# A hand-synchronised transformer block: pre-norm linear attention, then a top-1 mixture of 16 experts with a shared MLP, on all five engines

A Trainium2 kernel in raw Bass, reviewed for correctness before it was run.

## The reference

~~~python
import numpy as np
import jax
import jax.numpy as jnp
def _softmax(x, axis=-1):
    return jax.nn.softmax(x, axis=axis)
def _gelu(x):
    return jax.nn.gelu(x, approximate=True)
def _silu(x):
    return jax.nn.silu(x)
def _sigmoid(x):
    return jax.nn.sigmoid(x)
def _layernorm(x, axis=-1, eps=1e-05):
    m = jnp.mean(x, axis=axis, keepdims=True)
    v = jnp.var(x, axis=axis, keepdims=True)
    return (x - m) / jnp.sqrt(v + eps)
def _scatter_add(tgt, idx, src, axis=0):
    return tgt.at[idx].add(src)
def _segment_sum(src, seg, n):
    return jax.ops.segment_sum(src, seg, n)
kernel_name = 'mk_seq_preln_d1_jaxref_r8_cb44a8'
def setup_inputs(seed: int=0):
    np.random.seed(seed)
    _w = jnp.asarray
    def _L0_attn_setup():
        import jax, jax.numpy as jnp
        import numpy as np
        FEATS = 128
        HEAD = 16
        HEAD_DIM = FEATS // HEAD
        EPS = 1e-12
        def _l2norm(t):
            n = jnp.sqrt(jnp.sum(t * t, axis=-1, keepdims=True))
            return t / jnp.maximum(n, EPS)
        key = jax.random.key(seed)
        ks = jax.random.split(key, 10)
        s = 0.02
        inp = {'x': jax.random.normal(ks[0], (4, 256, FEATS), dtype=jnp.float32), 'Wq': jax.random.normal(ks[1], (FEATS, FEATS), dtype=jnp.float32) * s, 'bq': jnp.zeros((FEATS,), dtype=jnp.float32), 'Wk': jax.random.normal(ks[2], (FEATS, FEATS), dtype=jnp.float32) * s, 'bk': jnp.zeros((FEATS,), dtype=jnp.float32), 'Wv': jax.random.normal(ks[3], (FEATS, FEATS), dtype=jnp.float32) * s, 'bv': jnp.zeros((FEATS,), dtype=jnp.float32), 'Wo': jax.random.normal(ks[4], (FEATS, FEATS), dtype=jnp.float32) * s, 'bo': jnp.zeros((FEATS,), dtype=jnp.float32), 'm': jnp.full((HEAD,), 0.5, dtype=jnp.float32)}
        return inp
    _L0_attn_in = _L0_attn_setup()
    def _L0_ffn_setup():
        import jax, jax.numpy as jnp
        import numpy as np
        B, S, H = (2, 256, 128)
        N, F, SF, K = (16, 128, 512, 1)
        key = jax.random.key(seed)
        ks = jax.random.split(key, 7)
        std = 0.02
        return {'hidden_states': jax.random.normal(ks[0], (B, S, H), dtype=jnp.float32), 'router_w': jax.random.normal(ks[1], (N, H), dtype=jnp.float32) * std, 'gate_up_proj': jax.random.normal(ks[2], (N, H, 2 * F), dtype=jnp.float32) * std, 'down_proj': jax.random.normal(ks[3], (N, F, H), dtype=jnp.float32) * std, 'shared_gate_w': jax.random.normal(ks[4], (SF, H), dtype=jnp.float32) * std, 'shared_up_w': jax.random.normal(ks[5], (SF, H), dtype=jnp.float32) * std, 'shared_down_w': jax.random.normal(ks[6], (H, SF), dtype=jnp.float32) * std}
    _L0_ffn_in = _L0_ffn_setup()
    _d = {'L0_attn_x': _L0_attn_in['x'], 'L0_attn_Wq': _L0_attn_in['Wq'], 'L0_attn_bq': _L0_attn_in['bq'], 'L0_attn_Wk': _L0_attn_in['Wk'], 'L0_attn_bk': _L0_attn_in['bk'], 'L0_attn_Wv': _L0_attn_in['Wv'], 'L0_attn_bv': _L0_attn_in['bv'], 'L0_attn_Wo': _L0_attn_in['Wo'], 'L0_attn_bo': _L0_attn_in['bo'], 'L0_attn_m': _L0_attn_in['m'], 'L0_ffn_router_w': _L0_ffn_in['router_w'], 'L0_ffn_gate_up_proj': _L0_ffn_in['gate_up_proj'], 'L0_ffn_down_proj': _L0_ffn_in['down_proj'], 'L0_ffn_shared_gate_w': _L0_ffn_in['shared_gate_w'], 'L0_ffn_shared_up_w': _L0_ffn_in['shared_up_w'], 'L0_ffn_shared_down_w': _L0_ffn_in['shared_down_w']}
    _x0 = _d['L0_attn_x']
    _d['L0_attn_x'] = jax.random.normal(jax.random.fold_in(jax.random.key(seed), 1), (4, 1024, 128), dtype=_x0.dtype)
    del _x0
    return _d
def reference(L0_attn_x, L0_attn_Wq, L0_attn_bq, L0_attn_Wk, L0_attn_bk, L0_attn_Wv, L0_attn_bv, L0_attn_Wo, L0_attn_bo, L0_attn_m, L0_ffn_router_w, L0_ffn_gate_up_proj, L0_ffn_down_proj, L0_ffn_shared_gate_w, L0_ffn_shared_up_w, L0_ffn_shared_down_w):
    def _L0_attn_ref(x, Wq, bq, Wk, bk, Wv, bv, Wo, bo, m):
        import jax, jax.numpy as jnp
        import numpy as np
        FEATS = 128
        HEAD = 16
        HEAD_DIM = FEATS // HEAD
        EPS = 1e-12
        def _l2norm(t):
            n = jnp.sqrt(jnp.sum(t * t, axis=-1, keepdims=True))
            return t / jnp.maximum(n, EPS)
        b, n, f = x.shape
        def proj(W, bias):
            y = x @ W + bias
            return y.reshape(b, n, HEAD, HEAD_DIM).transpose(0, 2, 1, 3)
        q = _l2norm(proj(Wq, bq))
        k = _l2norm(proj(Wk, bk))
        v = proj(Wv, bv)
        sim = jnp.einsum('bhid,bhjd->bhij', q, k)
        sigma_m = jax.nn.sigmoid(m).reshape(1, HEAD, 1, 1)
        scaling = jnp.asarray(n, dtype=x.dtype) ** sigma_m
        attn = sim / scaling
        out = jnp.einsum('bhij,bhjd->bhid', attn, v)
        out = out.transpose(0, 2, 1, 3).reshape(b, n, f)
        return out @ Wo + bo
    def _L0_ffn_ref(hidden_states, router_w, gate_up_proj, down_proj, shared_gate_w, shared_up_w, shared_down_w):
        import jax, jax.numpy as jnp
        import numpy as np
        B, S, H = (2, 256, 128)
        N, F, SF, K = (16, 128, 512, 1)
        b, s, h = hidden_states.shape
        hidden = hidden_states.reshape(-1, h)
        t = hidden.shape[0]
        logits = hidden @ router_w.T
        top_vals, top_idx = jax.lax.top_k(logits, K)
        scores = jnp.full_like(logits, -jnp.inf)
        scores = scores.at[jnp.arange(t)[:, None], top_idx].set(top_vals)
        scores = jax.nn.sigmoid(scores.astype(jnp.float32)).astype(hidden.dtype)
        routed_in = hidden[None, :, :] * scores.T[:, :, None]
        gate_up = jnp.einsum('nth,nhf->ntf', routed_in, gate_up_proj)
        gate, up = jnp.split(gate_up, 2, axis=-1)
        routed_out = jnp.einsum('ntf,nfh->nth', up * jax.nn.silu(gate), down_proj)
        expert_sum = routed_out.sum(axis=0)
        shared = jax.nn.silu(hidden @ shared_gate_w.T) * (hidden @ shared_up_w.T) @ shared_down_w.T
        return (shared + expert_sum).reshape(b, s, h)
    x = L0_attn_x
    x = x + _L0_attn_ref(_layernorm(x, axis=-1), L0_attn_Wq, L0_attn_bq, L0_attn_Wk, L0_attn_bk, L0_attn_Wv, L0_attn_bv, L0_attn_Wo, L0_attn_bo, L0_attn_m)
    x = x + _L0_ffn_ref(_layernorm(x, axis=-1), L0_ffn_router_w, L0_ffn_gate_up_proj, L0_ffn_down_proj, L0_ffn_shared_gate_w, L0_ffn_shared_up_w, L0_ffn_shared_down_w)
    return x
_drawn_inputs = setup_inputs
def setup_inputs(seed=0):
    import zlib
    import numpy as np
    out = dict(_drawn_inputs(seed))
    spreads = {'L0_attn_bq': (0.0, 0.392),
     'L0_attn_bk': (0.0, 0.1),
     'L0_attn_bv': (0.0, 0.1),
     'L0_attn_bo': (0.0, 0.1),
     'L0_attn_m': (0.5, 0.6)}
    factors = {'L0_ffn_router_w': 8.0,
     'L0_ffn_gate_up_proj': 8.0,
     'L0_ffn_down_proj': 8.0,
     'L0_ffn_shared_gate_w': 4.85,
     'L0_ffn_shared_up_w': 4.812,
     'L0_ffn_shared_down_w': 4.825}
    for name, (base, spread) in spreads.items():
        noise = np.random.default_rng([zlib.crc32(name.encode()), seed]).standard_normal(out[name].shape)
        drawn = base * np.exp(spread * noise) if base else spread * noise
        out[name] = jnp.asarray(drawn.astype(out[name].dtype))
    for name, factor in factors.items():
        out[name] = (out[name] * factor).astype(out[name].dtype)
    return out
~~~

## The kernel

A first version; none has passed the check yet.

The kernel computes the whole block in fp32 with explicit semaphores. Attention has no softmax, so it is folded per batch into V^T·K, masked to head blocks and multiplied into Wo. Tokens are routed by one-hot counts and prefix sums into 48 zeroed slot tiles. A four-stage pipeline over 12 groups of four tiles then runs each tile with its own expert's weights, addressed by a register. The shared MLP runs in two pieces around the experts, and the results are gathered back and added to the residual.

~~~python
from contextlib import ExitStack
import numpy as np
import concourse.bass as bass
from concourse import mybir
ALU = mybir.AluOpType
ACT = mybir.ActivationFunctionType
AX = mybir.AxisListType
F32 = mybir.dt.float32
I32 = mybir.dt.int32
P = 128
def build_block(nc, x, Wq, bq, Wk, bk, Wv, bv, Wo, bo, m, router_w, gate_up, down, shared_gate, shared_up,
                shared_down, out):
    B, S, D = x.shape
    HEADS = m.shape[0]
    HD = D // HEADS
    E, _, F2 = gate_up.shape
    F = F2 // 2
    SF = shared_gate.shape[0]
    T = B * S
    NT = T // P
    TB = S // P
    Q = 4
    NQ = NT // Q
    QB = TB // Q
    KC = SF // P
    NG = -(-(NT + E - 1) // Q)
    SLOT_TILES = NG * Q
    SLOTS = SLOT_TILES * P
    QKV = 3 * D
    WE = F2 + D
    EPS = 1e-5
    C1 = 5
    assert D == P and F == P and QB == 2 and NG == 12 and KC == 4
    x_slots = nc.dram_tensor("x_slots", (SLOTS, D), F32, kind="Internal").ap()
    y_slots = nc.dram_tensor("y_slots", (SLOTS, D), F32, kind="Internal").ap()
    x_rows = x.rearrange("b (j p) d -> p (b j) d", p=P)
    out_rows = out.rearrange("b (j p) d -> p (b j) d", p=P)
    with ExitStack() as ctx:
        def sb(name, shape, dt=F32):
            return ctx.enter_context(nc.sbuf_tensor(name, shape, dt))
        def sem(name):
            return ctx.enter_context(nc.semaphore(name))
        xres = sb("xres", [P, NT, D])
        xn = sb("xn", [P, NT, D])
        hT = sb("hT", [P, T])
        gath = sb("gath", [P, NT, D])
        qkv = sb("qkv", [P, 2, TB, QKV])
        sq = sb("sq", [P, 2, Q, 2 * D])
        xnT = sb("xnT", [P, 2, Q * P])
        qT = sb("qT", [P, 2, Q * P])
        st1 = sb("st1", [P, NT, 6])
        mv1 = sb("mv1", [P, NT, 2])
        rs1 = sb("rs1", [P, NT])
        st2 = sb("st2", [P, NT, 6])
        mv2 = sb("mv2", [P, NT, 2])
        rs2 = sb("rs2", [P, NT])
        ss = sb("ss", [P, 2, TB, 2 * HEADS])
        rn = sb("rn", [P, 2, TB, 2 * HEADS])
        vkm = sb("vkm", [P, 2, D])
        wb = sb("wb", [P, 2, D])
        w_qkv = sb("w_qkv", [P, QKV])
        b_qkv = sb("b_qkv", [P, QKV])
        w_o = sb("w_o", [P, D])
        b_o = sb("b_o", [P, D])
        m_col = sb("m_col", [P, 1])
        m_tmp = sb("m_tmp", [P, 4])
        head_mask = sb("head_mask", [P, D])
        ident = sb("ident", [P, P])
        before = sb("before", [P, P])
        ones = sb("ones", [P, P])
        eps_col = sb("eps_col", [P, 1])
        zero_col = sb("zero_col", [P, 1])
        rw_in = sb("rw_in", [E, D])
        rwT = sb("rwT", [P, E])
        sg_in = sb("sg_in", [P, KC, D])
        su_in = sb("su_in", [P, KC, D])
        sd_in = sb("sd_in", [P, SF])
        sgT = sb("sgT", [P, SF])
        suT = sb("suT", [P, SF])
        sdT = sb("sdT", [P, KC, D])
        w_e = sb("w_e", [P, E, WE])
        rank_key = sb("rank_key", [P, NT, E])
        run_mask = sb("run_mask", [P, E, NT])
        top = sb("top", [P, NT])
        score = sb("score", [P, NT])
        key = sb("key", [P, NT, E])
        ktop = sb("ktop", [P, NT])
        hot = sb("hot", [P, E, NT])
        run = sb("run", [P, E, NT])
        cnt = sb("cnt", [P, E])
        tot = sb("tot", [P, E])
        tot_i = sb("tot_i", [P, E], I32)
        til_i = sb("til_i", [P, E], I32)
        til = sb("til", [P, E])
        til_end = sb("til_end", [P, E])
        base = sb("base", [P, E])
        pos_f = sb("pos_f", [P, NT])
        pos = sb("pos", [P, NT], I32)
        tile_no = sb("tile_no", [1, SLOT_TILES, E])
        past = sb("past", [1, SLOT_TILES, E])
        eid_f = sb("eid_f", [1, SLOT_TILES])
        eid = sb("eid", [1, SLOT_TILES], I32)
        sg_act = sb("sg_act", [P, 2, 512])
        s_act = sb("s_act", [P, 2, 512])
        yT = sb("yT", [P, 512])
        xg = sb("xg", [P, 2, Q, D])
        xgT = sb("xgT", [P, 2, Q * P])
        eg_act = sb("eg_act", [P, 2, Q, F])
        e_act = sb("e_act", [P, 2, Q, F])
        e_actT = sb("e_actT", [P, 2, Q * P])
        yg = sb("yg", [P, 2, Q, D])
        bank = [ctx.enter_context(nc.psum_tensor(f"bank{i}", [P, 512], F32)) for i in range(4)]
        pair = ctx.enter_context(nc.psum_tensor("quad_banks", [P, 4, 512], F32))
        ps_xT, ps_qy, ps_vk, ps_log = bank
        ps_yT, ps_y = bank[0], bank[1]
        ps_gT, ps_aT, ps_yg = bank[0], bank[1], bank[2]
        setup_bank = bank[3]
        ld_x0, ld_x, ld_wa, ld_ws, ld_we = sem("ld_x0"), sem("ld_x"), sem("ld_wa"), sem("ld_ws"), sem("ld_we")
        k_id, k_pool = sem("k_id"), sem("k_pool")
        z_done, zero_st = sem("z_done"), sem("zero_st")
        dch = sem("dch")
        ach = sem("ach")
        m_step = sem("m_step")
        var1, std1, rstd1, xn_rdy, xb_rdy = sem("var1"), sem("std1"), sem("rstd1"), sem("xn_rdy"), sem("xb_rdy")
        xT_mm, xT_sb = sem("xT_mm"), sem("xT_sb")
        qkv_mm, qkv_sb, sq_done, ss_done = sem("qkv_mm"), sem("qkv_sb"), sem("sq_done"), sem("ss_done")
        ssum, nrm, rn_rdy = sem("ssum"), sem("nrm"), sem("rn_rdy")
        v_rdy, q_rdy = sem("v_rdy"), sem("q_rdy")
        vk_mm, vkm_rdy, wb_mm, wb_rdy = sem("vk_mm"), sem("vkm_rdy"), sem("wb_mm"), sem("wb_rdy")
        qT_mm, qT_sb, y_mm, x1_rdy = sem("qT_mm"), sem("qT_sb"), sem("y_mm"), sem("x1_rdy")
        var2, std2, rstd2, h_rdy = sem("var2"), sem("std2"), sem("rstd2"), sem("h_rdy")
        su_mm, su_cp, log_mm = sem("su_mm"), sem("su_cp"), sem("log_mm")
        top_rdy, score_rdy, hs_rdy, cnt_rdy, cnt_mm, pos_rdy, eid_rdy = (
            sem("top_rdy"), sem("score_rdy"), sem("hs_rdy"), sem("cnt_rdy"), sem("cnt_mm"), sem("pos_rdy"),
            sem("eid_rdy"))
        scat = sem("scat")
        s_gu_mm, s_silu, s_act_rdy, s_dn_mm, s_dn_end = (
            sem("s_gu_mm"), sem("s_silu"), sem("s_act_rdy"), sem("s_dn_mm"), sem("s_dn_end"))
        yT_sb, yT_mm, sh_add = sem("yT_sb"), sem("yT_mm"), sem("sh_add")
        xg_ld = [sem("xg_ld0"), sem("xg_ld1")]
        gT_mm, gT_sb, e_gu_mm, e_silu, e_act_rdy = (
            sem("gT_mm"), sem("gT_sb"), sem("e_gu_mm"), sem("e_silu"), sem("e_act_rdy"))
        aT_mm, aT_sb, e_dn_mm, yg_rdy = sem("aT_mm"), sem("aT_sb"), sem("e_dn_mm"), sem("yg_rdy")
        yg_st = [sem("yg_st0"), sem("yg_st1")]
        gat = [sem(f"gat{c}") for c in range(NQ)]
        fin, out_st = sem("fin"), sem("out_st")
        block = ctx.enter_context(nc.Block())
        def tiles(c):
            return range(Q * c, Q * c + Q)
        def gate_up_banks(par):
            return pair[:, 2 * par:2 * par + 2, :].rearrange("p a (b n) -> p (a b) n", b=2)
        def over_groups(step, eng):
            step(0, 0, (0,))
            step(0, 1, (1, 0))
            step(1, 0, (2, 1, 0))
            step(1, 1)
            with eng.Fori(2, NG // 2) as i:
                step(i, 0)
                step(i, 1)
            step(NG // 2, 0, (3, 2, 1))
            step(NG // 2, 1, (3, 2))
            step(NG // 2 + 1, 0, (3,))
        @block.sync
        def _(sp):
            sp.dma_start(xres[:, 0:TB, :], x_rows[:, 0:TB, :]).then_inc(ld_x0, 16)
            for b in range(1, B):
                sp.dma_start(xres[:, b * TB:(b + 1) * TB, :], x_rows[:, b * TB:(b + 1) * TB, :]).then_inc(ld_x, 16)
            sp.dma_start(sg_in[:], shared_gate.rearrange("(k f) h -> f k h", f=P)).then_inc(ld_ws, 16)
            sp.dma_start(su_in[:], shared_up.rearrange("(k f) h -> f k h", f=P)).then_inc(ld_ws, 16)
            sp.dma_start(sd_in[:], shared_down).then_inc(ld_ws, 16)
            sp.dma_start(rw_in[:], router_w).then_inc(ld_ws, 16)
            sp.wait_ge(z_done, 1)
            rows = x_slots.rearrange("(p r) d -> p (r d)", p=P)
            zeros = gath[:, 0:SLOT_TILES // 4, :].rearrange("p j d -> p (j d)")
            for i in range(4):
                sp.dma_start(rows[:, i * zeros.shape[1]:(i + 1) * zeros.shape[1]], zeros).then_inc(zero_st, 16)
            sp.dma_start(w_e[:, :, 0:F2], gate_up.rearrange("e h f -> h e f")).then_inc(ld_we, 16)
            sp.dma_start(w_e[:, :, F2:WE], down.rearrange("e f h -> f e h")).then_inc(ld_we, 16)
            def slots(dram, g):
                return dram[bass.ds(g * (Q * P), Q * P), :].rearrange("(j p) d -> p j d", p=P)
            def load_group(g, par):
                sp.dma_start(xg[:, par], slots(x_slots, g)).then_inc(xg_ld[par], 16)
            def experts(i, par, stages=(3, 2, 1, 0)):
                g = i * 2 + par
                if 3 in stages:
                    sp.wait_ge(yg_rdy, g - 2)
                    sp.dma_start(slots(y_slots, g - 3), yg[:, (par - 3) % 2]).then_inc(yg_st[(par - 3) % 2], 16)
                if 0 in stages:
                    if not (isinstance(i, int) and g < 2):
                        sp.wait_ge(gT_mm, g - 1)
                    load_group(g, par)
            sp.wait_ge(scat, 16 * NT)
            over_groups(experts, sp)
            for c in range(NQ):
                sp.wait_ge(fin, c + 1)
                sp.dma_start(out_rows[:, Q * c:Q * c + Q, :], gath[:, Q * c:Q * c + Q, :]).then_inc(out_st, 16)
            sp.wait_ge(out_st, 16 * NQ)
        @block.gpsimd
        def _(pool):
            g = nc.gpsimd
            g.memset(ident[:], 0.0)
            g.memset(before[:], 1.0)
            g.memset(ones[:], 1.0)
            g.memset(head_mask[:], 1.0)
            g.memset(run_mask[:], 1.0)
            g.memset(eps_col[:], EPS)
            g.memset(zero_col[:], 0.0)
            g.memset(gath[:, 0:SLOT_TILES // 4, :], 0.0).then_inc(z_done, 1)
            pool.wait_ge(z_done, 1)
            g.affine_select(out=ident[:], in_=ident[:], compare_op=ALU.not_equal, fill=1.0, base=0,
                            pattern=[[-1, P]], channel_multiplier=1).then_inc(k_id, 1)
            g.affine_select(out=before[:], in_=before[:], compare_op=ALU.is_gt, fill=0.0, base=0,
                            pattern=[[1, P]], channel_multiplier=-1)
            g.affine_select(out=head_mask[:], in_=head_mask[:], compare_op=ALU.is_ge, fill=0.0, base=0,
                            pattern=[[-HD, HEADS], [0, HD]], channel_multiplier=1).then_inc(k_pool, 1)
            g.affine_select(out=run_mask[:], in_=run_mask[:], compare_op=ALU.not_equal, fill=0.0, base=0,
                            pattern=[[0, E], [1, NT]], channel_multiplier=0)
            g.iota(rank_key[:], pattern=[[0, NT], [-1, E]], base=E, channel_multiplier=0,
                   allow_small_or_imprecise_dtypes=True)
            g.iota(tile_no[:], pattern=[[1, SLOT_TILES], [0, E]], base=0, channel_multiplier=0,
                   allow_small_or_imprecise_dtypes=True)
            pool.wait_ge(k_pool, 1)
            g.affine_select(out=head_mask[:], in_=head_mask[:], compare_op=ALU.is_ge, fill=0.0, base=HD - 1,
                            pattern=[[HD, HEADS], [0, HD]], channel_multiplier=-1).then_inc(k_pool, 1)
            def norm(dst, src, mv, rs, t):
                return g.tensor_scalar(dst[:, t, :], src[:, t, :], mv[:, t, 0:1], rs[:, t:t + 1],
                                       ALU.subtract, ALU.mult)
            def norm_x(b):
                pool.wait_ge(rstd1, b + 1)
                for t in range(TB * b, TB * (b + 1)):
                    last = norm(xn, xres, mv1, rs1, t)
                    if t % Q == Q - 1:
                        last.then_inc(xn_rdy, 1)
            def add_bo(c):
                pool.wait_ge(xn_rdy, c + 1)
                g.tensor_tensor(xres[:, Q * c:Q * c + Q, :], xres[:, Q * c:Q * c + Q, :],
                                b_o[:].unsqueeze(1).broadcast_to([P, Q, D]), ALU.add).then_inc(xb_rdy, 1)
            def scale_heads(b, col, r_col, done):
                pool.wait_ge(rn_rdy, b + 1)
                for h in range(QB):
                    v = qkv[:, b % 2, Q * h:Q * h + Q, col:col + D].rearrange("p j (n d) -> p j n d", d=HD)
                    r = rn[:, b % 2, Q * h:Q * h + Q, r_col:r_col + HEADS].unsqueeze(3).broadcast_to([P, Q, HEADS, HD])
                    g.tensor_tensor(v, v, r, ALU.mult).then_inc(done, 1)
            def norm_h(b):
                pool.wait_ge(rstd2, b + 1)
                for t in range(TB * b, TB * (b + 1)):
                    last = norm(xn, xres, mv2, rs2, t)
                    if t % Q == Q - 1:
                        last.then_inc(h_rdy, 1)
            for b in range(B):
                norm_x(b)
                if b == 0:
                    pool.wait_ge(ld_wa, 16 * 9)
            add_bo(0)
            add_bo(1)
            for b in range(1, B + 2):
                if b - 1 < B:
                    scale_heads(b - 1, 2 * D, HEADS, v_rdy)
                    scale_heads(b - 1, 0, 0, q_rdy)
                    if b < B:
                        add_bo(2 * b)
                        add_bo(2 * b + 1)
                if b >= 2:
                    norm_h(b - 2)
            pool.wait_ge(zero_st, 64)
            pool.wait_ge(pos_rdy, 1)
            for t in range(NT):
                pool.wait_ge(hs_rdy, t + 1)
                g.indirect_dma_start(out=x_slots, out_offset=bass.IndirectOffsetOnAxis(ap=pos[:, t:t + 1], axis=0),
                                     in_=xn[:, t, :], in_offset=None).then_inc(scat, 16)
            for s in yg_st:
                pool.wait_ge(s, 16 * NG // 2)
            for t in range(NT):
                g.indirect_dma_start(out=gath[:, t, :], out_offset=None, in_=y_slots,
                                     in_offset=bass.IndirectOffsetOnAxis(ap=pos[:, t:t + 1], axis=0)
                                     ).then_inc(gat[t // Q], 16)
        @block.scalar
        def _(act):
            a = nc.scalar
            for dst, src in ((w_qkv[:, 0:D], Wq), (w_qkv[:, D:2 * D], Wk), (w_qkv[:, 2 * D:QKV], Wv),
                             (b_qkv[:, 0:D], bq.partition_broadcast(P)), (b_qkv[:, D:2 * D], bk.partition_broadcast(P)),
                             (b_qkv[:, 2 * D:QKV], bv.partition_broadcast(P)), (b_o[:], bo.partition_broadcast(P)),
                             (w_o[:], Wo), (m_col[:], m.unsqueeze(1).broadcast_to([HEADS, HD]))):
                act.dma_start(dst, src).then_inc(ld_wa, 16)
            act.wait_ge(ld_wa, 16 * 9)
            act.wait_ge(z_done, 1)
            a.activation(m_tmp[:, 0:1], m_col[:], ACT.Exp, bias=zero_col[:], scale=-1.0).then_inc(ach, 1)
            act.wait_ge(m_step, 1)
            a.activation(m_tmp[:, 3:4], m_tmp[:, 2:3], ACT.Exp, bias=zero_col[:],
                         scale=-float(np.log(S))).then_inc(ach, 1)
            def std(dst, mv, var, done, b):
                act.wait_ge(var, b + 1)
                a.activation(dst[:, TB * b:TB * (b + 1)], mv[:, TB * b:TB * (b + 1), 1], ACT.Sqrt,
                             bias=eps_col[:], scale=1.0).then_inc(done, 1)
            copies = [0]
            def copy_T(dst):
                copies[0] += 1
                act.wait_ge(xT_mm, copies[0])
                a.copy(dst, ps_xT[:]).then_inc(xT_sb, 1)
            def xnT_copy(c):
                if c >= 2:
                    act.wait_ge(qkv_mm, 2 * (c - 1))
                copy_T(xnT[:, c % 2])
            def square(c):
                b, h = divmod(c, QB)
                act.wait_ge(qkv_sb, 2 * (c + 1))
                if c >= 2:
                    act.wait_ge(ss_done, c - 1)
                a.activation(sq[:, c % 2], qkv[:, b % 2, Q * h:Q * h + Q, 0:2 * D], ACT.Square).then_inc(sq_done, 1)
            def head_norms(b):
                act.wait_ge(ssum, b + 1)
                a.activation(rn[:, b % 2], ss[:, b % 2], ACT.Sqrt).then_inc(nrm, 1)
            def qT_copy(c):
                act.wait_ge(qT_mm, c + 1)
                if c >= 2:
                    act.wait_ge(y_mm, c - 1)
                a.copy(qT[:, c % 2], ps_qy[:]).then_inc(qT_sb, 1)
            def wb_copy(b):
                act.wait_ge(wb_mm, b + 1)
                if b >= 2:
                    act.wait_ge(y_mm, QB * (b - 1))
                a.copy(wb[:, b % 2], ps_vk[:, D:2 * D]).then_inc(wb_rdy, 1)
            def weights_copy(n):
                act.wait_ge(su_mm, n + 1)
                dst = (sgT[:], suT[:], sdT[:].rearrange("p k d -> p (k d)"), rwT[:])[n]
                a.copy(dst, setup_bank[:, 0:dst.shape[1]]).then_inc(su_cp, 1)
            for b in range(B):
                std(rs1, mv1, var1, std1, b)
            xnT_copy(0)
            xnT_copy(1)
            square(0)
            square(1)
            weights_copy(0)
            for b in range(1, B + 2):
                if b < B:
                    xnT_copy(2 * b)
                if b - 1 < B:
                    head_norms(b - 1)
                if b < B:
                    xnT_copy(2 * b + 1)
                    square(2 * b)
                    square(2 * b + 1)
                if b == 1:
                    weights_copy(1)
                if b - 1 < B:
                    qT_copy(2 * b - 2)
                    wb_copy(b - 1)
                    qT_copy(2 * b - 1)
                    std(rs2, mv2, var2, std2, b - 1)
                if b == 1:
                    weights_copy(2)
                    weights_copy(3)
                if b >= 2:
                    for c in (2 * b - 4, 2 * b - 3):
                        copy_T(hT[:, 512 * c:512 * c + 512])
            act.wait_ge(top_rdy, 1)
            a.activation(score[:], top[:], ACT.Sigmoid).then_inc(score_rdy, 1)
            act.wait_ge(score_rdy, 1)
            act.wait_ge(xT_mm, 2 * NQ)
            for t in range(NT):
                a.activation(xn[:, t, :], xn[:, t, :], ACT.Copy, scale=score[:, t:t + 1]).then_inc(hs_rdy, 1)
            def silu_shared(c, k):
                n = c * KC + k
                act.wait_ge(s_gu_mm, n + 1)
                a.activation(sg_act[:, k % 2], pair[:, 2 * (k % 2)], ACT.Silu).then_inc(s_silu, 1)
            def yT_copy(c):
                act.wait_ge(s_dn_end, c + 1)
                a.copy(yT[:], ps_yT[:]).then_inc(yT_sb, 1)
            def shared(lo, hi):
                for k in range(KC):
                    silu_shared(lo, k)
                with act.Fori(lo + 1, hi) as c:
                    silu_shared(c, 0)
                    yT_copy(c - 1)
                    for k in range(1, KC):
                        silu_shared(c, k)
                yT_copy(hi - 1)
            def experts(i, par, stages=(3, 2, 1, 0)):
                g = i * 2 + par
                if 3 in stages:
                    act.wait_ge(e_dn_mm, g - 2)
                    if not (isinstance(i, int) and g < 5):
                        act.wait_ge(yg_st[(par - 5) % 2], (i + (par - 5) // 2 + 1) * 16)
                    a.copy(yg[:, (par - 3) % 2].rearrange("p j d -> p (j d)"), ps_yg[:]).then_inc(yg_rdy, 1)
                if 1 in stages:
                    act.wait_ge(e_gu_mm, g)
                    a.activation(eg_act[:, (par - 1) % 2], gate_up_banks((par - 1) % 2)[:, :, 0:F],
                                 ACT.Silu).then_inc(e_silu, 1)
                if 0 in stages:
                    act.wait_ge(gT_mm, g + 1)
                    a.copy(xgT[:, par], ps_gT[:]).then_inc(gT_sb, 1)
            shared(0, C1)
            over_groups(experts, act)
            shared(C1, NQ)
        @block.vector
        def _(dve):
            v = nc.vector
            links = [0]
            def link(ins):
                links[0] += 1
                ins.then_inc(dch, 1)
                dve.wait_ge(dch, links[0])
            def stats(b, st, mv, done):
                for t in range(TB * b, TB * (b + 1)):
                    last = v.bn_stats(st[:, t, :], xres[:, t, :])
                link(last)
                for t in range(TB * b, TB * (b + 1)):
                    last = v.bn_aggr(mv[:, t, :], st[:, t, :])
                last.then_inc(done, 1)
            def inv_std(b, rs, std, done):
                dve.wait_ge(std, b + 1)
                v.reciprocal(rs[:, TB * b:TB * (b + 1)], rs[:, TB * b:TB * (b + 1)]).then_inc(done, 1)
            def take_qkv(c):
                b, h = divmod(c, QB)
                for j in (0, 2):
                    dve.wait_ge(qkv_mm, 2 * c + j // 2 + 1)
                    if c >= 4:
                        dve.wait_ge(qT_mm, c - 3)
                        dve.wait_ge(vk_mm, b - 1)
                    v.tensor_tensor(qkv[:, b % 2, Q * h + j:Q * h + j + 2, :], pair[:, j:j + 2, 0:QKV],
                                    b_qkv[:].unsqueeze(1).broadcast_to([P, 2, QKV]), ALU.add).then_inc(qkv_sb, 1)
            def head_sums(c):
                b, h = divmod(c, QB)
                dve.wait_ge(sq_done, c + 1)
                if c >= 4 and h == 0:
                    dve.wait_ge(nrm, b - 1)
                v.tensor_reduce(ss[:, b % 2, Q * h:Q * h + Q, :],
                                sq[:, c % 2].rearrange("p j (n d) -> p j n d", d=HD), AX.X, ALU.add
                                ).then_inc(ss_done, 1)
            def clamp_sums(b):
                dve.wait_ge(ss_done, QB * (b + 1))
                v.tensor_scalar(ss[:, b % 2], ss[:, b % 2], 1e-24, None, ALU.max).then_inc(ssum, 1)
            def inv_norms(b):
                dve.wait_ge(nrm, b + 1)
                v.reciprocal(rn[:, b % 2], rn[:, b % 2]).then_inc(rn_rdy, 1)
            def mask_vk(b):
                dve.wait_ge(vk_mm, b + 1)
                if b >= 2:
                    dve.wait_ge(wb_mm, b - 1)
                v.tensor_tensor(vkm[:, b % 2], ps_vk[:, 0:D], head_mask[:], ALU.mult).then_inc(vkm_rdy, 1)
            def add_attn(c):
                dve.wait_ge(y_mm, c + 1)
                dve.wait_ge(xb_rdy, c + 1)
                r = xres[:, Q * c:Q * c + Q, :]
                v.tensor_tensor(r, ps_qy[:].rearrange("p (j d) -> p j d", d=D), r, ALU.add).then_inc(x1_rdy, 1)
            dve.wait_ge(ld_x0, 16)
            stats(0, st1, mv1, var1)
            dve.wait_ge(ach, 1)
            link(v.tensor_scalar(m_tmp[:, 1:2], m_tmp[:, 0:1], 1.0, None, ALU.add))
            v.reciprocal(m_tmp[:, 2:3], m_tmp[:, 1:2]).then_inc(m_step, 1)
            inv_std(0, rs1, std1, rstd1)
            dve.wait_ge(ld_x, 16 * (B - 1))
            for b in range(1, B):
                stats(b, st1, mv1, var1)
                inv_std(b, rs1, std1, rstd1)
                if b == 1:
                    dve.wait_ge(ach, 2)
                    dve.wait_ge(k_pool, 2)
                    link(v.tensor_scalar(head_mask[:], head_mask[:], m_tmp[:, 3:4], None, ALU.mult))
            take_qkv(0)
            take_qkv(1)
            head_sums(0)
            head_sums(1)
            clamp_sums(0)
            for b in range(1, B + 2):
                if b < B:
                    take_qkv(2 * b)
                if b - 1 < B:
                    inv_norms(b - 1)
                if b >= 2:
                    inv_std(b - 2, rs2, std2, rstd2)
                if b < B:
                    head_sums(2 * b)
                    take_qkv(2 * b + 1)
                if b - 1 < B:
                    mask_vk(b - 1)
                if b < B:
                    head_sums(2 * b + 1)
                    clamp_sums(b)
                if b - 1 < B:
                    add_attn(2 * b - 2)
                    add_attn(2 * b - 1)
                    dve.wait_ge(x1_rdy, QB * b)
                    stats(b - 1, st2, mv2, var2)
            dve.wait_ge(log_mm, NQ)
            dve.wait_ge(k_pool, 2)
            logits = ps_log[:].rearrange("p (t e) -> p t e", e=E)
            v.tensor_reduce(top[:], logits, AX.X, ALU.max).then_inc(top_rdy, 1)
            dve.wait_ge(top_rdy, 1)
            link(v.tensor_tensor(key[:], logits, top[:].unsqueeze(2).broadcast_to([P, NT, E]), ALU.is_equal))
            link(v.tensor_tensor(key[:], key[:], rank_key[:], ALU.mult))
            link(v.tensor_reduce(ktop[:], key[:], AX.X, ALU.max))
            link(v.tensor_tensor(hot[:].rearrange("p e t -> p t e"), key[:],
                                 ktop[:].unsqueeze(2).broadcast_to([P, NT, E]), ALU.is_equal))
            v.tensor_reduce(cnt[:], hot[:], AX.X, ALU.add).then_inc(cnt_rdy, 1)
            link(v.tensor_tensor_scan(run[:].rearrange("p e t -> p (e t)"), run_mask[:].rearrange("p e t -> p (e t)"),
                                      hot[:].rearrange("p e t -> p (e t)"), 0.0, ALU.mult, ALU.add))
            dve.wait_ge(cnt_mm, 1)
            link(v.tensor_scalar(tot_i[:], ps_vk[:, 32:32 + E], float(P - 1), None, ALU.add))
            link(v.tensor_scalar(til_i[:], tot_i[:], P.bit_length() - 1, None, ALU.logical_shift_right))
            link(v.tensor_copy(til[:], til_i[:]))
            link(v.tensor_tensor_scan(til_end[:], ones[:, 0:E], til[:], 0.0, ALU.mult, ALU.add))
            link(v.tensor_tensor(base[:], til_end[:], til[:], ALU.subtract))
            link(v.tensor_scalar(base[:], base[:], float(P), -1.0, ALU.mult, ALU.add))
            link(v.tensor_tensor(base[:], ps_vk[:, 0:E], base[:], ALU.add))
            link(v.tensor_tensor(run[:], run[:], base[:].unsqueeze(2).broadcast_to([P, E, NT]), ALU.add))
            link(v.tensor_tensor(run[:], run[:], hot[:], ALU.mult))
            link(v.tensor_reduce(pos_f[:], run[:].rearrange("p e t -> p t e"), AX.X, ALU.add))
            v.tensor_copy(pos[:], pos_f[:]).then_inc(pos_rdy, 1)
            link(v.tensor_tensor(past[:], til_end[0:1, :].unsqueeze(1).broadcast_to([1, SLOT_TILES, E]), tile_no[:],
                                 ALU.is_le))
            link(v.tensor_reduce(eid_f[:], past[:], AX.X, ALU.add))
            v.tensor_scalar(eid[:], eid_f[:], float(E - 1), float(WE), ALU.min, ALU.mult).then_inc(eid_rdy, 1)
            def act_shared(c, k):
                dve.wait_ge(s_silu, c * KC + k + 1)
                v.tensor_tensor(s_act[:, k % 2], pair[:, 2 * (k % 2) + 1], sg_act[:, k % 2], ALU.mult
                                ).then_inc(s_act_rdy, 1)
            def add_shared(c):
                dve.wait_ge(yT_mm, c + 1)
                r = xres[:, bass.ds(c * Q, Q), :]
                v.tensor_tensor(r, ps_y[:].rearrange("p (j d) -> p j d", d=D), r, ALU.add).then_inc(sh_add, 1)
            def shared(lo, hi):
                for k in range(KC):
                    act_shared(lo, k)
                with dve.Fori(lo + 1, hi) as c:
                    act_shared(c, 0)
                    act_shared(c, 1)
                    add_shared(c - 1)
                    act_shared(c, 2)
                    act_shared(c, 3)
                add_shared(hi - 1)
            def experts(i, par, stages=(3, 2, 1, 0)):
                g = i * 2 + par
                if 2 in stages:
                    dve.wait_ge(aT_mm, g - 1)
                    v.tensor_copy(e_actT[:, par], ps_aT[:]).then_inc(aT_sb, 1)
                if 1 in stages:
                    dve.wait_ge(e_silu, g)
                    v.tensor_tensor(e_act[:, (par - 1) % 2], gate_up_banks((par - 1) % 2)[:, :, F:F2],
                                    eg_act[:, (par - 1) % 2], ALU.mult).then_inc(e_act_rdy, 1)
            shared(0, C1)
            over_groups(experts, dve)
            shared(C1, NQ)
            for c in range(NQ):
                dve.wait_ge(gat[c], 16 * Q)
                dve.wait_ge(sh_add, min(c + 1, NQ))
                r = gath[:, Q * c:Q * c + Q, :]
                v.tensor_tensor(r, r, xres[:, Q * c:Q * c + Q, :], ALU.add).then_inc(fin, 1)
        @block.tensor
        def _(pe):
            te = nc.tensor
            pe.wait_ge(k_id, 1)
            turned = [0]
            def turn(src, c, ready):
                pe.wait_ge(ready, c + 1)
                if turned[0]:
                    pe.wait_ge(xT_sb, turned[0])
                turned[0] += 1
                for j, t in enumerate(tiles(c)):
                    last = te.transpose(ps_xT[:, P * j:P * j + P], src[:, t, :], ident[:])
                last.then_inc(xT_mm, 1)
            def project(c):
                if c == 0:
                    pe.wait_ge(ld_wa, 16 * 9)
                pe.wait_ge(xT_sb, copy_of_xn[c])
                for j in range(Q):
                    if j % 2 == 0 and c >= 1:
                        pe.wait_ge(qkv_sb, 2 * (c - 1) + j // 2 + 1)
                    last = te.matmul(pair[:, j, 0:QKV], xnT[:, c % 2, P * j:P * j + P], w_qkv[:], start=True, stop=True)
                    if j % 2:
                        last.then_inc(qkv_mm, 1)
            def v_by_k(b):
                if b >= 1:
                    pe.wait_ge(wb_rdy, b)
                for t in range(TB):
                    if t % Q == 0:
                        pe.wait_ge(v_rdy, QB * b + t // Q + 1)
                    last = te.matmul(ps_vk[:, 0:D], qkv[:, b % 2, t, 2 * D:QKV], qkv[:, b % 2, t, D:2 * D],
                                     start=(t == 0), stop=(t == TB - 1))
                last.then_inc(vk_mm, 1)
            def fold_wo(b):
                pe.wait_ge(vkm_rdy, b + 1)
                te.matmul(ps_vk[:, D:2 * D], vkm[:, b % 2], w_o[:], start=True, stop=True).then_inc(wb_mm, 1)
            def turn_q(c):
                b, h = divmod(c, QB)
                pe.wait_ge(q_rdy, c + 1)
                if c >= 1:
                    pe.wait_ge(x1_rdy, c)
                for j in range(Q):
                    last = te.transpose(ps_qy[:, P * j:P * j + P], qkv[:, b % 2, Q * h + j, 0:D], ident[:])
                last.then_inc(qT_mm, 1)
            def attend(c):
                pe.wait_ge(qT_sb, c + 1)
                pe.wait_ge(wb_rdy, c // QB + 1)
                for j in range(Q):
                    last = te.matmul(ps_qy[:, P * j:P * j + P], qT[:, c % 2, P * j:P * j + P], wb[:, c // QB % 2],
                                     start=True, stop=True)
                last.then_inc(y_mm, 1)
            def route(c):
                pe.wait_ge(xT_sb, turned[0])
                for t in tiles(c):
                    last = te.matmul(ps_log[:, E * t:E * t + E], hT[:, P * t:P * t + P], rwT[:], start=True, stop=True)
                last.then_inc(log_mm, 1)
            def turn_weights(n):
                if n == 0:
                    pe.wait_ge(ld_ws, 16 * 4)
                else:
                    pe.wait_ge(su_cp, n)
                if n == 3:
                    last = te.transpose(setup_bank[:, 0:E], rw_in[:], ident[0:E, 0:E])
                else:
                    for k in range(KC):
                        src = (sg_in[:, k, :], su_in[:, k, :], sd_in[:, P * k:P * k + P])[n]
                        last = te.transpose(setup_bank[:, P * k:P * k + P], src, ident[:])
                last.then_inc(su_mm, 1)
            copy_of_xn = {}
            for c in (0, 1):
                turn(xn, c, xn_rdy)
                copy_of_xn[c] = turned[0]
            project(0)
            project(1)
            turn_weights(0)
            for b in range(1, B + 2):
                if b < B:
                    for c in (2 * b, 2 * b + 1):
                        turn(xn, c, xn_rdy)
                        copy_of_xn[c] = turned[0]
                    project(2 * b)
                    project(2 * b + 1)
                if b == 1:
                    turn_weights(1)
                if b - 1 < B:
                    v_by_k(b - 1)
                    turn_q(2 * b - 2)
                    fold_wo(b - 1)
                    attend(2 * b - 2)
                    turn_q(2 * b - 1)
                    attend(2 * b - 1)
                if b == 1:
                    turn_weights(2)
                    turn_weights(3)
                    pe.wait_ge(su_cp, 4)
                if b >= 2:
                    for c in (2 * b - 4, 2 * b - 3):
                        turn(xn, c, h_rdy)
                        route(c)
            pe.wait_ge(cnt_rdy, 1)
            te.matmul(ps_vk[:, 0:E], before[:], cnt[:], start=True, stop=True)
            te.matmul(ps_vk[:, 32:32 + E], ones[:], cnt[:], start=True, stop=True).then_inc(cnt_mm, 1)
            def gate_up_shared(c, k, first=False):
                n = c * KC + k
                if not (first and k < 2):
                    pe.wait_ge(s_act_rdy, n - 1)
                h = hT[:, bass.ds(c * 512, 512)]
                te.matmul(pair[:, 2 * (k % 2)], sgT[:, P * k:P * k + P], h, start=True, stop=True)
                te.matmul(pair[:, 2 * (k % 2) + 1], suT[:, P * k:P * k + P], h, start=True, stop=True
                          ).then_inc(s_gu_mm, 1)
            def down_shared(c, k):
                pe.wait_ge(s_act_rdy, c * KC + k + 1)
                if k == 0:
                    pe.wait_ge(yT_sb, c)
                mm = te.matmul(ps_yT[:], sdT[:, k, :], s_act[:, k % 2], start=(k == 0), stop=(k == KC - 1))
                if k == KC - 1:
                    mm.then_inc(s_dn_end, 1)
            def turn_y(c, first=False):
                pe.wait_ge(yT_sb, c + 1)
                pe.wait_ge(sh_add, c)
                for j in range(Q):
                    last = te.transpose(ps_y[:, P * j:P * j + P], yT[:, P * j:P * j + P], ident[:])
                last.then_inc(yT_mm, 1)
            def shared(lo, hi):
                gate_up_shared(lo, 0, lo == 0)
                for k in range(1, KC):
                    gate_up_shared(lo, k, lo == 0)
                    down_shared(lo, k - 1)
                with pe.Fori(lo + 1, hi) as c:
                    gate_up_shared(c, 0)
                    down_shared(c - 1, KC - 1)
                    gate_up_shared(c, 1)
                    down_shared(c, 0)
                    turn_y(c - 1)
                    for k in range(2, KC):
                        gate_up_shared(c, k)
                        down_shared(c, k - 1)
                down_shared(hi - 1, KC - 1)
                turn_y(hi - 1)
            def columns(g):
                _, vals = nc.values_load_multi_w_load_instructions(
                    eid[0:1, bass.ds(g * Q, Q)], engines=(mybir.EngineType.PE,), min_val=0, max_val=(E - 1) * WE)
                return vals
            w_cols = w_e[:].rearrange("p e c -> p (e c)")
            def experts(i, par, stages=(3, 2, 1, 0)):
                g = i * 2 + par
                if 3 in stages:
                    cols = columns(g - 3)
                    pe.wait_ge(aT_sb, g - 2)
                    pe.wait_ge(yg_rdy, g - 3)
                    for j in range(Q):
                        mm = te.matmul(ps_yg[:, P * j:P * j + P], e_actT[:, (par - 3) % 2, P * j:P * j + P],
                                       w_cols[:, bass.ds(cols[j] + F2, D)], start=True, stop=True)
                    mm.then_inc(e_dn_mm, 1)
                if 2 in stages:
                    pe.wait_ge(e_act_rdy, g - 1)
                    pe.wait_ge(aT_sb, g - 2)
                    for j in range(Q):
                        mm = te.transpose(ps_aT[:, P * j:P * j + P], e_act[:, par, j, :], ident[:])
                    mm.then_inc(aT_mm, 1)
                if 1 in stages:
                    cols = columns(g - 1)
                    pe.wait_ge(gT_sb, g)
                    for j in range(Q):
                        mm = te.matmul(gate_up_banks((par - 1) % 2)[:, j, :], xgT[:, (par - 1) % 2, P * j:P * j + P],
                                       w_cols[:, bass.ds(cols[j], F2)], start=True, stop=True)
                    mm.then_inc(e_gu_mm, 1)
                if 0 in stages:
                    pe.wait_ge(xg_ld[par], (i + 1) * 16)
                    pe.wait_ge(gT_sb, g)
                    for j in range(Q):
                        mm = te.transpose(ps_gT[:, P * j:P * j + P], xg[:, par, j, :], ident[:])
                    mm.then_inc(gT_mm, 1)
            shared(0, C1)
            pe.wait_ge(eid_rdy, 1)
            pe.wait_ge(ld_we, 32)
            over_groups(experts, pe)
            shared(C1, NQ)
_INS = ["L0_attn_x", "L0_attn_Wq", "L0_attn_bq", "L0_attn_Wk", "L0_attn_bk", "L0_attn_Wv", "L0_attn_bv", "L0_attn_Wo",
        "L0_attn_bo", "L0_attn_m", "L0_ffn_router_w", "L0_ffn_gate_up_proj", "L0_ffn_down_proj",
        "L0_ffn_shared_gate_w", "L0_ffn_shared_up_w", "L0_ffn_shared_down_w"]
def kernel(**inputs):
    import concourse.bacc as bacc
    from concourse.bass_utils import run_bass_kernel_spmd
    nc = bacc.Bacc("TRN2", target_bir_lowering=False, num_devices=1)
    arrays = {name: np.ascontiguousarray(inputs[name]) for name in _INS}
    args = [nc.dram_tensor(name, a.shape, F32, kind="ExternalInput").ap() for name, a in arrays.items()]
    out = nc.dram_tensor("out", arrays["L0_attn_x"].shape, F32, kind="ExternalOutput").ap()
    build_block(nc, *args, out)
    return run_bass_kernel_spmd(nc, [arrays], core_ids=[0]).results[0]["out"]
~~~

## The check

The check is the build for the chip, then a run in the instruction-level simulator with its race detector on. The run must end, and the outputs must be finite and agree with the reference within bounds. The ways it can end:

A. it passes
B. a data race: two accesses to the same memory (SBUF, PSUM or DRAM) that nothing orders, a PSUM bank conflict among them
C. a semaphore race: a wait that different increments can meet, or an increment or clear that is not ordered with a wait and can change what the wait sees
D. deadlock or hang: instructions wait on each other for ever, whether the build finds the cycle, the simulator stops, or the run times out
E. NaN or inf turns up in an output or on the way
F. wrong values: finite, but they differ from the reference by more than the check allows
G. a read of memory that was never written or still holds another tile's data, or an access out of bounds
H. the build refuses the kernel: no space, an operand or instruction that the hardware rules do not allow, or a check of the builder such as low-precision accumulation
I. the chip stops the program with an error

## The review, before the run

Sizes: NT=32, TB=8, NQ=8, NG=12, SLOT_TILES=48, WE=384.

**Space.** The SBUF tensors sum to about 211,200 bytes per partition. The Trainium skill's "SBUF — State Buffer" page leaves about 208 KiB (212,992). It fits with roughly 1.7 KiB spare, even if small tensors are padded. PSUM is four single banks plus `quad_banks`, exactly eight.

**Front phase.**
- `project(c)` waits `qkv_sb` 2(c-1)+1, then +2, before rewriting a bank pair. Safe.
- `take_qkv(c)` for c>=4 waits `qT_mm` c-3 and `vk_mm` b-1. This covers PE reads of batch b-2; the Square reads and Pool scaling precede `q_rdy`.
- The `xT_mm`/`xT_sb` order is the same on PE and ACT: xn 0–5, h 0–1, xn 6–7, h 2–7.
- `rn` has no direct reuse wait. ACT's earlier `qT_copy` of batch b-2 implies `q_rdy`, so Pool has finished reading.
- `ps_vk`: `fold_wo` waits `vkm_rdy`, and the next `v_by_k` waits `wb_rdy`. No start flag lands inside an open accumulation.
- `ps_qy`: `attend` waits `qT_sb`, and `turn_q` waits `x1_rdy`.
- `setup_bank` becomes `ps_log` only after `pe.wait_ge(su_cp, 4)`.
- Walking b=1..5 on four engines finds no cycle. For example, `square(3)` needs `take_qkv(3)`, which follows `head_sums(2)`, which needs only `square(2)`.

**Routing.** Inclusive run + exclusive partition prefix + 128·tile start − 1 gives unique positions. At most 47 tiles are used. Ties go to the lowest expert through `rank_key`. Dependent DVE steps are joined by `link`. All 6144 rows of `x_slots` are zeroed, and `zero_st` 64 precedes scatter. `scat` is awaited only at its total of 512.

**Shared MLP.** `gate_up_shared` n waits `s_act_rdy` n-1, so n-2 has left its banks. `down(n-2)` precedes `gate_up(n)` on PE, which protects `s_act`. `yT_copy(c)` needs `down(c,3)`, which follows `turn_y(c-1)`. At the restart, c=5 waits 19 and then 20, both reached.

**Expert pipeline.**
- Prologue, loop i=2..5 and epilogue run each stage once for groups 0..11.
- xg: load g waits `gT_mm` g-1, so the transposes of g-2 are done and one DMA per semaphore is in flight.
- yg: at g=5 ACT waits `yg_st[0]` 16; at g=12 `yg_st[1]` 64; at g=14 80. Each is the store of group g-5. At g=4 the value is 0.
- Pair banks: stage 2 waits `e_act_rdy` g-1 before stage 1 reuses the set last read for g-3.
- `ps_aT` shares a bank with `ps_y`. There is no direct `sh_add` wait, but `e_act_rdy` 1 follows `add_shared(4)` in DVE order.
- `ps_yg` shares a bank with `ps_vk`; `eid_rdy` closes it.
- Both `yg_st` semaphores end at 96, as Pool expects before gathering.

**Rows and columns.** The largest column is 5760+256+128=6144, the exact width of `w_cols`. Every `y_slots` row is stored before the gather.

**Numerics.** All is fp32. Clamping the sum at 1e-24 matches the norm floor of 1e-12. exp(-ln S·sigmoid(m)) matches the scaling. Unselected experts contribute zero. A near-tie flip in routing is unlikely.

**Least trust.** Nothing in the dataflow fails, so the doubt is with builder and detector:
- The load of `m_col[:]` ([128,1]) from `m.unsqueeze(1).broadcast_to([HEADS, HD])` ([16,8]) agrees only in element count.
- The two-level `affine_select` pattern on the flat `head_mask` has the same character.
- Thirty-two scatters into `x_slots` fly together. Their rows are disjoint, but a detector that charges the whole tensor would object.
- The SBUF margin is thin.

Of these, the `m_col` load deserves the least trust.

Chances: A 0.62, B 0.08, C 0.03, D 0.05, E 0.01, F 0.04, G 0.02, H 0.13, I 0.02.

Forecast: A

## The result

The version passed the check.

## Why

The printed result is one pass of the whole kernel. No run leaves out a wait, so the slips below are read from the code and not run.

**Setup doubts.** `m.unsqueeze(1).broadcast_to([HEADS, HD])` is [16, 8] and `m_col` is [128, 1]. In flat order, source element (h, d) is number 8h+d, so partition 8h+d gets head h. That matches the 8-row blocks of `head_mask`, which `m_tmp[:, 3:4]` then scales by partition. The build took the load and the outputs agreed. The SBUF tensors sum to about 211,200 bytes, and the build found room.

**Vector chains.** The "VectorE: DVE Perf Modes" page of the Trainium skill says the drain between two Vector instructions does not make a read after write safe. The kernel waits on its own increments. `link` does this through the routing arithmetic, and `dve.wait_ge(x1_rdy, QB * b)` stands between `add_attn` and `stats`. Without that line `bn_stats` could read `xres` before the residual landed.

**Routing.** A slot is 128 times the expert's first tile, plus tokens on lower partitions, plus the inclusive run, minus 1. The scan restarts per expert because `run_mask` is 0 at t=0. Dropping the `-1.0` would shift every token by one slot, and an expert with a full last tile would spill into the next expert's. The 32 scatters share `scat`, but SP waits only for the total, `16 * NT`, so no partial count is trusted. `pool.wait_ge(zero_st, 64)` puts the zero fill before them.

**Expert input.** `sp.wait_ge(gT_mm, g - 1)` means groups 0 to g-2 are transposed, and group g reuses the buffer of g-2. With `g - 2` the load of group 2 could overwrite rows still being read; from g=3 on, SP's preceding wait for `yg_rdy` g-2 also orders the load, because PE's stage 3 of step g follows its transposes of step g-1.

**Expert output.** ACT's copy at step g fills the buffer last used by group g-5. At i=2, par=1 the wait is on `yg_st[0]`, (2-2+1)·16 = 16, the store of group 0. At i=6, par=0 it is on `yg_st[1]`, (6-3+1)·16 = 64, the store of group 7. At i=7, par=0 it is for 80, the store of group 9, and one less there would let ACT write under that store. Each parity has its own semaphore and at most one store in flight.

**PSUM reuse.** In a PE step stage 2 comes before stage 1, so `pe.wait_ge(e_act_rdy, g - 1)` has passed before group g-1 takes the banks last read for group g-3. `ps_aT` is `ps_y`: the first transposes there, at g=2, wait for `e_act_rdy` 1, which the Vector engine raises after `add_shared(4)`. `ps_yg` is `ps_vk`: `pe.wait_ge(eid_rdy, 1)` comes after the last Vector read of the counts.

**Re-entering the shared MLP.** For c=5, k=0, n is 20 and PE waits for `s_act_rdy` 19. The first five chunks raised it to 20. `down_shared(5, 0)` waits for `yT_sb` 5, which `yT_copy(4)` supplied.

**No cycle in a step.** PE's stage 3 precedes its stage 0. SP's load of group g stands behind `yg_rdy` g-2, which needs ACT's copy and, of PE's work in that step, only stage 3, so PE can wait for the load afterwards.

**Not settled.** One pass does not show which waits are needed, nor how near any token came to a routing tie or the error bound.

## On a chip

ScalarE's tables are approximate: the "ScalarE: Activation LUTs" page lists budgets of 400 ULP for exp and 65536 for sqrt, and the code uses Sqrt before the layer norms and head norms that lead to the top-1 choice. If chip and simulator differ there, a token near a tie could go to another expert; nothing shown measures that margin. Nothing shown ran on a chip.

## The review in hindsight

The forecast was right. What decided it was working the reuse waits out as numbers across prologue, loop and epilogue: `yg_st` at g=5, 12 and 14, and the c=5 restart. It also found the indirect orderings, such as `e_act_rdy` 1 following `add_shared(4)`, where no direct wait on the reused bank stands.

One step stopped short. Of the `m_col` load it said the shapes agree "only in element count" and gave it the least trust. Counting the flat order, 8h+d on both sides, would have shown that the values are right if the load pairs elements in that order, and left that pairing and the builder's acceptance open. The doubt about the 32 scatters was fair: their rows are disjoint by the slot formula, and how the detector treats indirect writes could not be read from the code. The pass answers that for this kernel.

## What to carry to other kernels

In a software pipeline with hand-written semaphores, write each wait as "which group's increment is this" and evaluate it at the first guarded step, inside the loop and in the epilogue. When a PSUM bank gets a second name in a later phase, find the wait that follows the last reader under the old name; it may be indirect. Where several DMAs share one semaphore, wait only for the total, or keep one in flight per semaphore.
